# A change to a kernel

A Trainium2 kernel in raw Bass. Each change is traced through the code before it is run; then its result is given, and at the end why.

## The inputs

The reference program's inputs, by name, type and shape:

~~~text
x: float32 [6250, 256]
src: int32 [200000]
dst: int32 [200000]
L0_gnn_W: float32 [512, 256]
L0_gnn_b: float32 [256]
L0_mix_W_qkv: float32 [256, 768]
L0_mix_b_qkv: float32 [768]
L0_mix_W_out: float32 [256, 256]
L0_mix_b_out: float32 [256]
L0_ffn_router_w: float32 [8, 256]
L0_ffn_w1: float32 [8, 682, 256]
L0_ffn_w2: float32 [8, 256, 682]
L0_ffn_w3: float32 [8, 682, 256]
~~~

## The kernel

This version passes the check below. Parts that the changes do not touch are left out, as marked.

~~~python
import concourse.bass as bass
from concourse import mybir
from contextlib import ExitStack
P = 128
F32 = mybir.dt.float32
F16 = mybir.dt.float16
I32 = mybir.dt.int32
U32 = mybir.dt.uint32
ALU = mybir.AluOpType
ACT = mybir.ActivationFunctionType
AX = mybir.AxisListType
RMAX = bass.bass_isa.ReduceOp.max
NODES = 6250
C = 256
KC = C // P
TILES = -(-NODES // P)
NPAD = TILES * P
LAST = NODES - (TILES - 1) * P
EDGES = 200000
ET = -(-EDGES // P)
# ... lines 21 to 26 left out
EXP = 8
# ... lines 28 to 34 left out
BT = 4
# ... lines 36 to 41 left out
XS = 1024.0
TROW = 64
EPS_LN, EPS_DIV, EPS_NORM = 1e-5, 1e-7, 1e-12
TINY = 1e-30
RSQRT_MAGIC = float(0x5F3759DF)
# ... lines 47 to 66 left out
PAIRS = P // 2
# ... lines 68 to 70 left out
OH = 8
GI = PAIRS // OH
AD = 2 * TILES
XW = 2 * C + 2
# ... lines 75 to 77 left out
def some(n):
    return not (isinstance(n, int) and n == 0)
# ... lines 80 to 98 left out
def gnn_mix_moe(nc, x, srcT, dstT, dst_rows, Wg, bg, Wq, Wk, WvT, bq, bk, bv, Wo, bo, rwT, wT, outT):
    with ExitStack() as ctx:
# ... lines 101 to 128 left out
        adj = at("adj", [P, 2, TILES, P], F16, 34112)
# ... lines 130 to 133 left out
        xres = at("xres", [P, TILES, XW], F16, 86048)
        GROUP = EXP * 2 * WEXP
        xt = at("xt", [P, 2, BT, C], F32, GROUP)
        xnt = at("xnt", [P, 2, BT, C], F32, GROUP + 8192)
        neigh = at("neigh", [P, 2, BT, C], F32, GROUP + 16384)
        query = at("query", [P, BT, C], F32, GROUP + 24576)
        turned = at("turned", [P, BT, C], F32, GROUP + 28672)
        graph = at("graph", [P, BT, C], F32, GROUP + 32768)
        x2 = at("x2", [P, BT, C], F32, GROUP + 36864)
# ... lines 143 to 162 left out
        FIXED = GROUP + 50688
        wq_s = at("wq_s", [P, KC, C], F32, FIXED)
        wg_s = at("wg_s", [P, 2 * KC, C], F32, FIXED + 2048)
        mix = at("mix", [P, KC, C], F32, FIXED + 6144)
        wvo = at("wvo", [P, KC, C], F32, FIXED + 8192)
        bq_b = at("bq_b", [P, C], F32, FIXED + 10240)
        bg_b = at("bg_b", [P, C], F32, FIXED + 11264)
        co_b = at("co_b", [P, C], F32, FIXED + 12288)
        rw_s = at("rw_s", [P, KC, EXP], F32, FIXED + 13312)
        ident = at("ident", [P, P], F32, FIXED + 13376)
        ident_h = at("ident_h", [P, P], F16, FIXED + 13888)
        before = at("before", [P, P], F32, FIXED + 14144)
        ones = at("ones", [P, P], F32, FIXED + 14656)
        padrow = at("padrow", [P, XROW], F16, FIXED + 15168)
        lane = at("lane", [P, P], F16, FIXED + 16256)
        SMALL = FIXED + 16512
# ... lines 179 to 182 left out
        base = at("base", [P, TILES], F32, SMALL + 864)
        nodeid = at("nodeid", [P, BT * NODE_GROUPS], I32, SMALL + 1088)
        tab = at("tab", [P, 3, TROW], I32, SMALL + 1312)
        erow = at("erow", [P, 2 * C + 2], F16, SMALL + 2080)
        ehot = at("ehot", [P, P], F16, SMALL + 3136)
        esrc = at("esrc", [P, 1], I32, SMALL + 3392)
        edst = at("edst", [P, 1], I32, SMALL + 3424)
        edf = at("edf", [P, 1], F32, SMALL + 3456)
        sc = at("sc", [P, 96], F32, SMALL + 3488)
# ... lines 192 to 195 left out
        st = at("st", [P, 64], F32, SMALL + 4544)
# ... lines 197 to 199 left out
        held = at("held", [P, 8], F32, SMALL + 8992)
# ... lines 201 to 212 left out
        place = at("place", [P, BT, EXP], F32, SMALL + 6048)
# ... lines 214 to 226 left out
        def tiles4(a):
            return a.rearrange("p (t c) -> p t c", c=C)
# ... lines 229 to 244 left out
        ra, rb = by_tile_t[:, 0, :, :], by_tile_t[:, 1, :, :]
# ... lines 246 to 252 stand in the diff
        s_rng = sem("s_rng")
# ... lines 254 to 263 left out
        s_tile = sems("s_tile", 2)
        s_xi = sem("s_xi")
        s_xr = sem("s_xr")
# ... lines 267 to 302 left out
        s_mp = sem("s_mp")
        s_mix = sem("s_mix")
# ... lines 305 to 319 left out
        s_agg = sem("s_agg")
        s_nei = sem("s_nei")
        s_pool = sem("s_pool")
        s_sp = sem("s_sp")
        s_xs = sem("s_xs")
        s_xh = sem("s_xh")
        s_xd = sem("s_xd")
        s_query_psum = sem("s_query_psum")
        s_neigh_psum = sem("s_neigh_psum")
        s_query = sem("s_query")
        s_neigh_t = sem("s_neigh_t")
        s_square = sem("s_square")
        s_query_norm = sem("s_query_norm")
        s_graph_psum = sem("s_graph_psum")
        s_value_psum = sem("s_value_psum")
        s_value = sem("s_value")
        s_square_psum = sem("s_square_psum")
        s_square_t = sem("s_square_t")
        s_graph = sem("s_graph")
        s_graph_norm = sem("s_graph_norm")
        s_attn_psum = sem("s_attn_psum")
        s_x1 = sem("s_x1")
        s_stat = sem("s_stat")
        s_norm2 = sem("s_norm2")
        s_norm2_psum = sem("s_norm2_psum")
        s_norm2_t = sem("s_norm2_t")
# ... lines 346 to 351 left out
        s_slot = sem("s_slot")
# ... lines 353 to 363 left out
        s_turn = sem("s_turn")
# ... lines 365 to 370 stand in the diff
            n, k = divmod(c, 2 * KC * EXP // 2)
# ... lines 372 to 384 left out
        def pairs(n):
            return [(i, range(2 * i, min(2 * i + 2, n))) for i in range((n + 1) // 2)]
# ... lines 387 to 394 left out
        def key_tiles(r):
            half, which = divmod(r - 2, 2)
            tiles = ((mine_a, mine_b), (late_a, late_b))[half][which]
# ... lines 398 to 417 left out
        def _(sp):
# ... lines 419 to 449 left out
            def step(s, k, sizes):
                if n := sizes[0]:
                    sp.wait_ge(s_lnl, s + 1)
                    sp.dma_start(rows_of(XH, BT * s, n), xhb[k % 2][:, 0:n, :]).then_inc(s_xst[k % 2], 16)
                    sp.dma_start(xres[:, BT * s:BT * s + n, 0:2 * C], xhb[k % 2][:, 0:n, :]).then_inc(s_xst[k % 2], 16)
# ... lines 455 to 472 left out
            first_pass(step)
# ... lines 474 to 482 stand in the diff
                sp.dma_start(xnt[:, par, 0:n, :], rows_of(XT, BT * g, n)).then_inc(s_tile[par], 16)
# ... lines 484 to 693 left out
        def _(act):
# ... lines 695 to 720 left out
            def step(s, k, sizes):
# ... lines 722 to 750 left out
                if n := sizes[-1]:
                    o = BT * ((k - 1) % 2)
                    for i, tiles in pairs(n):
# ... lines 754 to 756 left out
                        for m in tiles:
                            last = act.activation(key2[o + m], bank[6 + i][:, (m % 2) * C:(m % 2) * C + C], ACT.Square,
                                                  accum_out=sc[:, 80 + o + m:81 + o + m])
# ... lines 760 to 764 left out
            act.activation(wvo[:, :, :].rearrange("p k c -> p (k c)"), bank[2][:, :], ACT.Copy).then_inc(s_wvc, 1)
            def split_high(c):
# ... lines 767 to 772 left out
                act.activation(split(c)[0], raw(c), ACT.Copy, scale=cst[:, n:n + 1]).then_inc(s_whi, 1)
# ... lines 774 to 784 left out
            def node_group(g, par, sums):
                n = tiles_in(g)
                for k in range(STEPS):
                    q, i = divmod(k, GI)
# ... lines 789 to 840 stand in the diff
# ... lines 841 to 843 left out
            def silu(i, a):
# ... lines 845 to 848 left out
                act.activation(sig[:, o:m], H1[a][:, 0:m - o], ACT.Silu, scale=cst[:, 3:4]).then_inc(s_sig[a], 1)
            def high(i, k, a):
                act.wait_ge(s_htp[a], i + 1)
                act.activation(hh[:, k % 2, 0, 3 * a:3 * a + 3, :], HTP[a][:, 0:HALF].rearrange("p (t n) -> p t n", n=P),
                               ACT.Copy).then_inc(s_hi[a], 1)
            def turn_input(i, k):
                act.wait_ge(s_xtp, i + 1)
                act.activation(xbt[:, k % 2, :], XTP[:, 0:C].bitcast(F16), ACT.Copy).then_inc(s_xt, 1)
# ... lines 857 to 868 left out
            for g in range(NODE_GROUPS):
# ... lines 870 to 873 left out
                act.activation(outs[:, g % 2, 0, 0:n], bank[2 * (g % 2)][:, 0:n], ACT.Copy).then_inc(s_outs[0], 1)
        @block.tensor
        def _(pe):
# ... lines 877 to 882 left out
            def build(t, i):
                pe.wait_ge(s_hot, GI * t + i + 1)
                if some(t) or i:
                    pe.wait_ge(s_adj, GI * t + i)
                for w in range(OH):
                    last = pe.matmul(AB[w // 4][:, (w % 4) * AD:(w % 4 + 1) * AD], hot[:, i % 2, w // 2, 0:P, w % 2],
# ... lines 889 to 915 stand in the diff
# ... lines 916 to 927 left out
                else:
                    tiles, _, _, n = key_tiles(r)
# ... lines 930 to 985 left out
            pe.drain().then_inc(s_zero, 1)
# ... lines 987 to 1003 left out
            for k in range(KC):
                for d in range(KC):
                    last = pe.matmul(bank[4][:, k * C:(k + 1) * C], kxs[:, d, k * P:(k + 1) * P], wvo[:, d, :],
                                     start=(d == 0), stop=(d == KC - 1))
            last.then_inc(s_mp, 1)
# ... lines 1009 to 1019 stand in the diff
                n = tiles_in(g)
                for k in range(STEPS):
                    q, i = divmod(k, GI)
                    t = BT * (g + 1) + q
# ... lines 1024 to 1095 stand in the diff
            node_groups(pe, node_group)
# ... lines 1097 to 1157 left out
            for g in range(NODE_GROUPS):
# ... lines 1159 to 1163 left out
                for c in range(KC):
                    for q in range(n):
                        last = pe.transpose(bank[2 * (g % 2) + c][:, q * P:(q + 1) * P],
                                            sums_in[:, g // 2 % 2, g % 2, q, c * P:(c + 1) * P], ident[:, :])
                last.then_inc(s_turn, 1)
        @block.vector
# ... lines 1170 to 1187 stand in the diff
            dve.wait_ge(s_const, 12)
            def ranges():
# ... lines 1190 to 1197 left out
                dve.drain().then_inc(s_mark, 1)
# ... lines 1199 to 1267 left out
            def range_table():
# ... lines 1269 to 1278 left out
                a, b_ = run
                for step in (1, 2, 4, 8, 16, 32):
# ... lines 1281 to 1283 left out
                    a, b_ = b_, a
                link()
# ... lines 1286 to 1291 stand in the diff
                if loads:
# ... lines 1293 to 1400 left out
            dve.drain().then_inc(s_ck, 1)
            first_pass(step)
            dve.tensor_reduce(sc[:, 0:3], wmx[:, :].rearrange("p (n t) -> p n t", n=3), AX.X, ALU.max)
            dve.drain().then_inc(s_nloc, 1)
            def weight_scales():
# ... lines 1406 to 1418 left out
                dve.drain().then_inc(s_cst, 1)
            def one_hots(t, i):
                dve.wait_ge(s_used, GI * t + i + 1)
                first = PAIRS * t + OH * i
                for o, n, key in ((0, P, key_b), (P, AD, key_a)):
                    by_two = (P, OH // 2, n, 2)
                    keys_ = key[:, ds(first, OH)].rearrange("p (w two) -> p w two", two=2)
# ... lines 1426 to 1448 stand in the diff
                n = chunk_weight(c)
                high, low = split(c)
                dve.scalar_tensor_tensor(out=low, in0=raw(c), scalar=cst[:, n:n + 1], in1=high,
                                         op0=ALU.mult, op1=ALU.subtract).then_inc(s_wlo, 1)
                if c == CHUNKS - 4:
# ... lines 1454 to 1459 stand in the diff
            one_hots(1, 0)
            weight_scales()
            dve.wait_ge(s_kx, TILES)
            dve.tensor_copy(kxs.rearrange("p k c -> p (k c)"), bank[0][:, :]).then_inc(s_kxs, 1)
# ... lines 1464 to 1485 left out
            dve.drain().then_inc(s_mix, 1)
            for k in range(STEPS):
                q, i = divmod(k, GI)
# ... lines 1489 to 1495 stand in the diff
                    neighbours(q, q, 0)
            def node_group(g, par, sums):
                n = tiles_in(g)
                bt = (P, n, EXP)
                for k in range(STEPS):
                    q, i = divmod(k, GI)
                    q1, i1 = divmod(k + 1, GI)
                    t = BT * (g + 1) + q1 + 1
# ... lines 1504 to 1541 stand in the diff
                        link()
                        dve.tensor_scalar(st[:, 36:44], st[:, 36:44], EPS_NORM, None, ALU.max)
                        link()
                        dve.reciprocal(st[:, 28:36], st[:, 36:44])
# ... lines 1546 to 1593 stand in the diff
                        for q_ in range(n):
                            dve.max(top[:, q_, :], logit[:, q_, :])
# ... lines 1596 to 1602 stand in the diff
                        dve.tensor_copy(two[:, :, 0:n].rearrange("p k q -> p q k"), idx8[:, 0:n, 0:2])
# ... lines 1604 to 1610 left out
                        for q_ in range(n):
                            link()
# ... lines 1613 to 1619 stand in the diff
# ... lines 1620 to 1627 left out
                        for j in range(2):
# ... lines 1629 to 1637 stand in the diff
                            dve.tensor_tensor(where[:, j, 0:n, :], pick[:, j, 0:n, :], place[:, 0:n, :], ALU.mult)
# ... lines 1639 to 1643 left out
                        dve.drain().then_inc(s_slot, 1)
                    if k < sums and i == GI - 1:
                        neighbours(BT * (g + 1) + q, q, 1 - par)
# ... lines 1647 to 1653 stand in the diff
            link()
            dve.tensor_scalar(c8[2].bitcast(I32), c8[1].bitcast(I32), 0x7FFFFFFF - (P - 1), None, ALU.bitwise_and)
# ... lines 1656 to 1660 left out
            a, b_ = c8[5], c8[6]
            for step_ in (1, 2, 4):
# ... lines 1663 to 1665 left out
                a, b_ = b_, a
# ... lines 1667 to 1754 left out
~~~

## The check

Each version is built for the chip and then run in the instruction-level simulator with its race detector on. The run must end, and the outputs must be finite and agree with the reference within bounds. A version can fail by a data race, a semaphore race, a deadlock, NaN or inf, wrong values, a read of memory that it has not written, or a refusal by the build. The simulator fills memory that was never written with NaN and refuses most reads of bytes that still belong to an earlier tile. The race detector takes semaphore waits and drains, with what follows from them, as order. Queue order serves between TensorE's matmuls and transposes, except in the row-tile case below; on another engine it does not order a compute instruction's write after an earlier compute instruction's read, whatever the distance. It also counts as data races, when nothing orders them, two engines on one PSUM bank and 32-partition quadrant, reads included; two matmuls from different row tiles of one tiling mode into one bank and quadrant; and two Pool instructions in which different Q7 cores both read or both write the same 16 partitions, the cores being counted from each operand's start partition. A wait on an engine's compute instruction covers its earlier compute instructions. Most reads of SBUF or PSUM bytes last written under another tensor's name are refused, padding included.

## Change 1, to the kernel above

~~~diff
--- before.py
+++ after.py
@@ -246,7 +246,8 @@
         rloc, rall = rng[:, 100:100 + 2 * TILES], rng[:, 200:200 + 2 * TILES]
         run = [rng[:, 300 + 64 * i:300 + 64 * i + TILES] for i in range(2)]
         bank = [ctx.enter_context(nc.psum_tensor(f"bank{i}", [P, 512], F32)) for i in range(8)]
-        PQ, PT, PR, AG, AB = bank[0:2], bank[2:4], bank[4], bank[5], bank[6:8]
+        PQ, PT, AG, AB = bank[0:2], bank[2:4], bank[4:6], bank[6:8]
+        PR = bank[6][:, OH // 2 * AD:512]
         H1, H3, HTP, XTP, YP = bank[0:2], bank[2:4], bank[4:6], bank[6], bank[7]
         s_wld = sem("s_wld")
         s_bo = sem("s_bo")
@@ -365,6 +366,8 @@
         s_outs = sems("s_outs", 2)
         block = ctx.enter_context(nc.Block())
         ds = bass.ds
+        def halves_of(n):
+            return [(j, range(2 * j, min(2 * j + 2, n))) for j in range((n + 1) // 2)]
         def rows_of(t, first, n):
             return t[ds(first * P, n * P), :].rearrange("(t p) c -> p t c", p=P)
         def raw(c):
@@ -474,9 +477,9 @@
             def load_nodes(g, par):
                 n = tiles_in(g)
                 if not isinstance(g, int) or g > 1:
-                    sp.wait_ge(s_norm2, g - 1)
+                    sp.wait_ge(s_norm2, 2 * (g - 1))
                     sp.sem_inc(s_sp, 1)
-                    sp.wait_ge(s_value_psum, g - 1)
+                    sp.wait_ge(s_value_psum, 2 * (g - 1))
                     sp.sem_inc(s_sp, 1)
                     sp.wait_ge(s_x1st[par], 8 * (g - par))
                 sp.dma_start(xt[:, par, 0:n, :], rows_of(x, BT * g, n)).then_inc(s_tile[par], 16)
@@ -789,52 +792,49 @@
                     t = BT * (g + 1) + q + 1
                     if k < sums and not (isinstance(t, int) and t >= TILES):
                         adjacency(t, q + 1, i)
-                    if k == 1:
-                        act.wait_ge(s_neigh_psum, g + 1)
-                        for j, tiles in pairs(n):
-                            last = act.activation(turned[:, 2 * j:2 * j + len(tiles), :],
-                                                  PT[j][:, 0:len(tiles) * C].rearrange("p (t c) -> p t c", c=C), ACT.Copy)
-                        last.then_inc(s_neigh_t, 1)
-                    if k == 2:
-                        act.wait_ge(s_query, g + 1)
-                    if k in (2, 3):
-                        for m in range(2 * (k - 2), min(2 * (k - 1), n)):
-                            act.activation(query[:, m, :], query[:, m, :], ACT.Square, accum_out=st[:, m:m + 1])
-                    if k == 3:
-                        act.drain().then_inc(s_square, 1)
-                    if k in (4, 5):
-                        for m in range(2 * (k - 4), min(2 * (k - 3), n)):
-                            act.activation(x2[:, m, :], query[:, m, :], ACT.Square, accum_out=st[:, 4 + m:5 + m])
-                    if k == 5:
+                    for j, tiles in halves_of(n):
+                        both = slice(tiles[0], tiles[-1] + 1)
+                        a, b_ = tiles[0], tiles[-1]
+                        if k == 2 + 2 * j:
+                            act.wait_ge(s_neigh_psum, 2 * g + j + 1)
+                            act.activation(turned[:, both, :], PT[j][:, 0:len(tiles) * C].rearrange("p (t c) -> p t c", c=C), ACT.Copy)\
+                                .then_inc(s_neigh_t, 1)
+                        if k == 4 + 2 * j:
+                            act.wait_ge(s_query, 2 * g + j + 1)
+                            act.activation(query[:, a, :], query[:, a, :], ACT.Square, accum_out=st[:, a:a + 1])
+                        if k == 5 + 2 * j:
+                            if b_ > a:
+                                act.activation(query[:, b_, :], query[:, b_, :], ACT.Square, accum_out=st[:, b_:b_ + 1])
+                            act.drain().then_inc(s_square, 1)
+                        if k == 6 + 2 * j:
+                            for m in tiles:
+                                act.activation(x2[:, m, :], query[:, m, :], ACT.Square, accum_out=st[:, 4 + m:5 + m])
+                        if k == 8 + 2 * j:
+                            act.wait_ge(s_graph, 2 * g + j + 1)
+                            act.activation(graph[:, both, :], graph[:, both, :], ACT.Relu)
+                            act.drain()
+                        if k == 9 + j:
+                            act.wait_ge(s_square_psum, 2 * g + j + 1)
+                            act.activation(turned[:, both, :], PT[j][:, 0:len(tiles) * C].rearrange("p (t c) -> p t c", c=C), ACT.Copy)\
+                                .then_inc(s_square_t, 1)
+                        if k == 9 + 2 * j:
+                            for m in tiles:
+                                act.activation(x2[:, m, :], graph[:, m, :], ACT.Square, accum_out=st[:, 8 + m:9 + m])
+                        if k == 22 + j:
+                            act.wait_ge(s_stat, g + 1)
+                            for m in tiles:
+                                act.activation(x2[:, m, :], xt[:, par, m, :], ACT.Identity,
+                                               scale=st[:, 16 + m:17 + m], bias=st[:, 20 + m:21 + m])
+                            act.drain().then_inc(s_norm2, 1)
+                    if k == 8:
                         act.drain().then_inc(s_query_norm, 1)
-                    if k == 6:
-                        act.wait_ge(s_square_psum, g + 1)
-                        for j, tiles in pairs(n):
-                            last = act.activation(turned[:, 2 * j:2 * j + len(tiles), :],
-                                                  PT[j][:, 0:len(tiles) * C].rearrange("p (t c) -> p t c", c=C), ACT.Copy)
-                        last.then_inc(s_square_t, 1)
-                    if k == 7:
-                        act.wait_ge(s_graph, g + 1)
-                        act.activation(graph[:, 0:n, :], graph[:, 0:n, :], ACT.Relu)
-                        act.drain()
-                    if k in (8, 9):
-                        for m in range(2 * (k - 8), min(2 * (k - 7), n)):
-                            act.activation(x2[:, m, :], graph[:, m, :], ACT.Square, accum_out=st[:, 8 + m:9 + m])
-                    if k == 9:
+                    if k == 11:
                         act.drain().then_inc(s_graph_norm, 1)
-                    if k == 18:
-                        act.wait_ge(s_stat, g + 1)
-                    if k in (18, 19):
-                        for m in range(2 * (k - 18), min(2 * (k - 17), n)):
-                            act.activation(x2[:, m, :], xt[:, par, m, :], ACT.Identity,
-                                           scale=st[:, 16 + m:17 + m], bias=st[:, 20 + m:21 + m])
-                    if k == 19:
-                        act.drain().then_inc(s_norm2, 1)
-                    if k == 20:
+                    if k == 24:
                         if not isinstance(g, int) or g > 1:
                             act.wait_ge(s_scat[par], 2 * BT * 8 * (g - par))
                         act.activation(xrow[:, par, 0:n, 0:C], x2[:, 0:n, :], ACT.Copy, scale=XS).then_inc(s_high, 1)
-                    if k == 25:
+                    if k == 29:
                         act.wait_ge(s_less, g + 1)
                         act.activation(ex[:, 0:n, :], less[:, 0:n, :], ACT.Exp).then_inc(s_exp, 1)
             node_groups(act, node_group)
@@ -889,27 +889,30 @@
                                      hot[:, i % 2, w // 2, P:P + AD, w % 2],
                                      start=True, stop=True)
                 last.then_inc(s_used, 1)
-            def gather_sum(t, q, i):
+            def gather_sum(t, q, i, extra):
+                A = AG[q % 2]
                 if i == 0:
-                    pe.wait_ge(s_nei, t + 1)
+                    if some(t):
+                        pe.wait_ge(s_nei, t)
                     pe.wait_ge(s_adj, GI * t + GI)
                 for a in range(TILES * i // GI, TILES * (i + 1) // GI):
-                    pe.matmul(AG[:, 0:C], adj[:, q % 2, a, :], xres[:, a, 0:C], start=(a == 0), stop=False, skip_group_check=True)
-                    pe.matmul(AG[:, 0:C + 1], adj[:, q % 2, a, :], xres[:, a, C:2 * C + 1], start=False, stop=(a == TILES - 1),
-                              skip_group_check=True)
+                    pe.matmul(A[:, 0:C], adj[:, q % 2, a, :], xres[:, a, 0:C], start=(a == 0), stop=False, skip_group_check=True)
+                    last = pe.matmul(A[:, 0:C + 1], adj[:, q % 2, a, :], xres[:, a, C:2 * C + 1], start=False,
+                                     stop=(a == TILES - 1), skip_group_check=True)
+                if i == GI - 1:
+                    last.then_inc(s_agg, 1)
                 if i == 0:
-                    n = pe.value_load(tab[0:1, 1, ds(t, 1)], min_val=0, max_val=ET)
-                    with pe.If(n > 0):
-                        done = pe.value_load(tab[0:1, 2, ds(t, 1)], min_val=0, max_val=ET * TILES)
-                        with pe.Fori(0, n) as k:
-                            pe.wait_ge(s_xr, (done + k) * 16 + 16)
-                            pe.wait_ge(s_xh, done + k + 1)
-                            pe.matmul(AG[:, 0:C], ehot[:, :], erow[:, 0:C], start=False, stop=False,
-                                      skip_group_check=True)
-                            pe.matmul(AG[:, 0:C + 1], ehot[:, :], erow[:, C:2 * C + 1], start=False, stop=False,
-                                      skip_group_check=True).then_inc(s_xd, 1)
-                if i == GI - 1:
-                    pe.drain().then_inc(s_agg, 1)
+                    with pe.If(extra > 0):
+                        n = pe.value_load(tab[0:1, 1, ds(t, 1)], min_val=0, max_val=ET)
+                        with pe.If(n > 0):
+                            done = pe.value_load(tab[0:1, 2, ds(t, 1)], min_val=0, max_val=ET * TILES)
+                            with pe.Fori(0, n) as k:
+                                pe.wait_ge(s_xr, (done + k) * 16 + 16)
+                                pe.wait_ge(s_xh, done + k + 1)
+                                pe.matmul(A[:, 0:C], ehot[:, :], erow[:, 0:C], start=False, stop=False,
+                                          skip_group_check=True)
+                                pe.matmul(A[:, 0:C + 1], ehot[:, :], erow[:, C:2 * C + 1], start=False, stop=False,
+                                          skip_group_check=True).then_inc(s_xd, 1)
             def round_(s, r):
                 a, b_ = round_banks(s)
                 if r == 0:
@@ -1009,11 +1012,13 @@
             pe.wait_ge(s_xst[0], 48 * 7)
             pe.wait_ge(s_xst[1], 48 * 6)
             pe.wait_ge(s_tab, 1)
+            extra = pe.value_load(tab[0:1, 0, TROW - 1:TROW], min_val=0, max_val=1)
             for q in range(BT):
+                if q == 1:
+                    pe.wait_ge(s_mix, 1)
                 for i in range(GI):
                     build(q + 1, i)
-                    gather_sum(q, q, i)
-            pe.wait_ge(s_mix, 1)
+                    gather_sum(q, q, i, extra)
             def half(q):
                 return slice((q % 2) * C, (q % 2) * C + C)
             def node_group(g, par, sums):
@@ -1024,72 +1029,86 @@
                     if k < sums:
                         if not (isinstance(t, int) and t + 1 >= TILES):
                             build(t + 1, i)
-                        gather_sum(t, q, i)
+                        gather_sum(t, q, i, extra)
                     if k == 0:
-                        pe.wait_ge(s_nei, BT * g + n + 1)
+                        pe.wait_ge(s_x1, g)
+                        pe.wait_ge(s_norm2_t, g)
+                        pe.wait_ge(s_tile[par], 16 * (g - par) + 32)
+                    if k < min(BT, n):
+                        for c in range(KC):
+                            last = pe.matmul(PQ[k // 2][:, half(k)], xnt[:, par, k, c * P:(c + 1) * P], wq_s[:, c, :],
+                                             start=(c == 0), stop=(c == KC - 1))
+                        if k % 2 or k == n - 1:
+                            last.then_inc(s_query_psum, 1)
+                        pe.wait_ge(s_nei, BT * g + k + 2)
+                        for c in range(KC):
+                            o = (k % 2) * C + c * P
+                            last = pe.transpose(PT[k // 2][:, o:o + P], neigh[:, par, k, c * P:(c + 1) * P], ident[:, :])
+                        if k % 2 or k == n - 1:
+                            last.then_inc(s_neigh_psum, 1)
+                    if 4 <= k < 4 + n:
+                        m = k - 4
+                        if m % 2 == 0:
+                            pe.wait_ge(s_neigh_t, 2 * g + m // 2 + 1)
+                            pe.wait_ge(s_query, 2 * g + m // 2 + 1)
+                        for c in range(2 * KC):
+                            lhs = xnt[:, par, m, c * P:(c + 1) * P] if c < KC else turned[:, m, (c - KC) * P:(c - KC + 1) * P]
+                            last = pe.matmul(PQ[m // 2][:, half(m)], lhs, wg_s[:, c, :], start=(c == 0), stop=(c == 2 * KC - 1))
+                        if m % 2 or m == n - 1:
+                            last.then_inc(s_graph_psum, 1)
+                    if 8 <= k < 8 + n:
+                        m = k - 8
+                        if m % 2 == 0:
+                            pe.wait_ge(s_graph, 2 * g + m // 2 + 1)
+                        for c in range(KC):
+                            last = pe.matmul(PQ[m // 2][:, half(m)], xnt[:, par, m, c * P:(c + 1) * P], wvo[:, c, :],
+                                             start=(c == 0), stop=(c == KC - 1))
+                        if m % 2 or m == n - 1:
+                            last.then_inc(s_value_psum, 1)
+                    if k in (8, 9):
+                        for j, tiles in halves_of(n):
+                            if j == k - 8:
+                                pe.wait_ge(s_square, 2 * g + j + 1)
+                                for m in tiles:
+                                    for c in range(KC):
+                                        o = (m % 2) * C + c * P
+                                        last = pe.transpose(PT[j][:, o:o + P], query[:, m, c * P:(c + 1) * P], ident[:, :])
+                                last.then_inc(s_square_psum, 1)
+                    if 12 <= k < 12 + n:
+                        m = k - 12
+                        if m % 2 == 0:
+                            pe.wait_ge(s_square_t, 2 * g + m // 2 + 1)
+                            pe.wait_ge(s_value, 2 * g + m // 2 + 1)
+                        for c in range(KC):
+                            last = pe.matmul(PQ[m // 2][:, half(m)], turned[:, m, c * P:(c + 1) * P], mix[:, c, :],
+                                             start=(c == 0), stop=(c == KC - 1))
+                        if m % 2 or m == n - 1:
+                            last.then_inc(s_attn_psum, 1)
+                    if k in (23, 24):
+                        for j, tiles in halves_of(n):
+                            if j == k - 23:
+                                pe.wait_ge(s_norm2, 2 * g + j + 1)
+                                for m in tiles:
+                                    for c in range(KC):
+                                        o = (m % 2) * C + c * P
+                                        last = pe.transpose(PT[j][:, o:o + P], x2[:, m, c * P:(c + 1) * P], ident[:, :])
+                                last.then_inc(s_norm2_psum, 1)
+                    if k == 26:
+                        pe.wait_ge(s_norm2_t, g + 1)
                         pe.wait_ge(s_slot, g)
-                        pe.wait_ge(s_tile[par], 16 * (g - par) + 32)
-                        for q in range(n):
+                        for q_ in range(n):
                             for c in range(KC):
-                                last = pe.matmul(PQ[q // 2][:, half(q)], xnt[:, par, q, c * P:(c + 1) * P], wq_s[:, c, :],
-                                                 start=(c == 0), stop=(c == KC - 1))
-                        last.then_inc(s_query_psum, 1)
-                        for q in range(n):
-                            for c in range(KC):
-                                o = (q % 2) * C + c * P
-                                last = pe.transpose(PT[q // 2][:, o:o + P], neigh[:, par, q, c * P:(c + 1) * P], ident[:, :])
-                        last.then_inc(s_neigh_psum, 1)
-                    if k == 4:
-                        pe.wait_ge(s_neigh_t, g + 1)
-                        pe.wait_ge(s_query, g + 1)
-                        for q in range(n):
-                            for c in range(2 * KC):
-                                lhs = xnt[:, par, q, c * P:(c + 1) * P] if c < KC else turned[:, q, (c - KC) * P:(c - KC + 1) * P]
-                                last = pe.matmul(PQ[q // 2][:, half(q)], lhs, wg_s[:, c, :], start=(c == 0), stop=(c == 2 * KC - 1))
-                        last.then_inc(s_graph_psum, 1)
-                        pe.wait_ge(s_square, g + 1)
-                        for q in range(n):
-                            for c in range(KC):
-                                o = (q % 2) * C + c * P
-                                last = pe.transpose(PT[q // 2][:, o:o + P], query[:, q, c * P:(c + 1) * P], ident[:, :])
-                        last.then_inc(s_square_psum, 1)
-                    if k == 8:
-                        pe.wait_ge(s_graph, g + 1)
-                        for q in range(n):
-                            for c in range(KC):
-                                last = pe.matmul(PQ[q // 2][:, half(q)], xnt[:, par, q, c * P:(c + 1) * P], wvo[:, c, :],
-                                                 start=(c == 0), stop=(c == KC - 1))
-                        last.then_inc(s_value_psum, 1)
-                    if k == 11:
-                        pe.wait_ge(s_square_t, g + 1)
-                        pe.wait_ge(s_value, g + 1)
-                        for q in range(n):
-                            for c in range(KC):
-                                last = pe.matmul(PQ[q // 2][:, half(q)], turned[:, q, c * P:(c + 1) * P], mix[:, c, :],
-                                                 start=(c == 0), stop=(c == KC - 1))
-                        last.then_inc(s_attn_psum, 1)
-                    if k == 20:
-                        pe.wait_ge(s_norm2, g + 1)
-                        for q in range(n):
-                            for c in range(KC):
-                                o = (q % 2) * C + c * P
-                                last = pe.transpose(PT[q // 2][:, o:o + P], x2[:, q, c * P:(c + 1) * P], ident[:, :])
-                        last.then_inc(s_norm2_psum, 1)
-                    if k == 23:
-                        pe.wait_ge(s_norm2_t, g + 1)
-                        for q in range(n):
-                            for c in range(KC):
-                                last = pe.matmul(PR[:, q * EXP:(q + 1) * EXP], turned[:, q, c * P:(c + 1) * P], rw_s[:, c, :],
+                                last = pe.matmul(PR[:, q_ * EXP:(q_ + 1) * EXP], turned[:, q_, c * P:(c + 1) * P], rw_s[:, c, :],
                                                  start=(c == 0), stop=(c == KC - 1))
                         last.then_inc(s_logits, 1)
-                    if k == 27:
+                    if k == 30:
                         pe.wait_ge(s_mask, g + 1)
                         rows_ = LAST if isinstance(g, int) and g == NODE_GROUPS - 1 else P
-                        o = PR[:, 64:64 + n * EXP]
+                        o = PR[:, 32:32 + n * EXP]
                         pe.matmul(o, before[0:rows_, :], mask[0:rows_, 0:n, :].rearrange("p q e -> p (q e)"), start=True, stop=False)
                         last = pe.matmul(o, ones[:, :], tally[:, 0:n, :].rearrange("p q e -> p (q e)"), start=False, stop=True)
                         if rows_ == LAST:
-                            o = PR[:, 128:128 + EXP]
+                            o = PR[:, 64:64 + EXP]
                             pe.matmul(o, ones[0:LAST, :], mask[0:LAST, 0, :], start=True, stop=False)
                             last = pe.matmul(o, ones[:, :], tally[:, 0, :], start=False, stop=True)
                         last.then_inc(s_rank, 1)
@@ -1170,18 +1189,18 @@
         def _(dve):
             def link(_=None):
                 dve.drain()
+            def refine(y, v, t):
+                link()
+                dve.tensor_tensor(t, y, y, ALU.mult)
+                link()
+                dve.scalar_tensor_tensor(out=t, in0=t, scalar=-0.5, in1=v, op0=ALU.mult, op1=ALU.mult)
+                link()
+                dve.scalar_tensor_tensor(out=y, in0=t, scalar=1.5, in1=y, op0=ALU.add, op1=ALU.mult)
             def rsqrt(y, v, t):
                 link()
                 dve.tensor_scalar(y.bitcast(I32), v.bitcast(I32), -0.5, RSQRT_MAGIC, ALU.mult, ALU.add)
                 for _ in range(3):
-                    link()
-                    dve.tensor_tensor(t, y, y, ALU.mult)
-                    link()
-                    dve.tensor_tensor(t, t, v, ALU.mult)
-                    link()
-                    dve.tensor_scalar(t, t, -0.5, 1.5, ALU.mult, ALU.add)
-                    link()
-                    dve.tensor_tensor(y, y, t, ALU.mult)
+                    refine(y, v, t)
                 link()
             dve.sem_inc(s_zero, 1)
             dve.memset(tab[:, :, :], 0)
@@ -1286,6 +1305,7 @@
                 dve.tensor_tensor(a, a, rall[:, 0:TILES], ALU.subtract)
                 link()
                 dve.tensor_copy(tab[:, 2, 0:TILES], a)
+                dve.tensor_copy(tab[:, 0, TROW - 1:TROW], held[:, 3:4])
                 dve.drain().then_inc(s_tab, 1)
             def step(s, k, sizes):
                 loads = not isinstance(s, int) or 2 * s < 3 * LOADS
@@ -1426,23 +1446,25 @@
                     last = dve.tensor_tensor(hot[:, i % 2, :, o:o + n, :], count[:, None, o:o + n, :].broadcast_to(by_two),
                                              keys_[:, :, None, :].broadcast_to(by_two), ALU.is_equal)
                 last.then_inc(s_hot, 1)
-            def one_hots_extra(t):
-                n = dve.value_load(tab[0:1, 1, ds(t, 1)], min_val=0, max_val=ET)
-                with dve.If(n > 0):
-                    done = dve.value_load(tab[0:1, 2, ds(t, 1)], min_val=0, max_val=ET * TILES)
-                    with dve.Fori(0, n) as k:
-                        dve.wait_ge(s_xs, done + k + 1)
-                        dve.wait_ge(s_xd, done + k + 1)
-                        dve.tensor_scalar(edf[:, :], edst[:, :], base[:, ds(t, 1)], None, ALU.subtract)
-                        dve.drain()
-                        dve.tensor_scalar(ehot[:, :], lane[:, :], edf[:, 0:1], None, ALU.is_equal).then_inc(s_xh, 1)
+            def one_hots_extra(t, extra):
+                with dve.If(extra > 0):
+                    n = dve.value_load(tab[0:1, 1, ds(t, 1)], min_val=0, max_val=ET)
+                    with dve.If(n > 0):
+                        done = dve.value_load(tab[0:1, 2, ds(t, 1)], min_val=0, max_val=ET * TILES)
+                        with dve.Fori(0, n) as k:
+                            dve.wait_ge(s_xs, done + k + 1)
+                            dve.wait_ge(s_xd, done + k + 1)
+                            dve.tensor_scalar(edf[:, :], edst[:, :], base[:, ds(t, 1)], None, ALU.subtract)
+                            dve.drain()
+                            dve.tensor_scalar(ehot[:, :], lane[:, :], edf[:, 0:1], None, ALU.is_equal).then_inc(s_xh, 1)
             def neighbours(t, q, par):
+                A = AG[q % 2]
                 dve.wait_ge(s_agg, t + 1)
-                dve.tensor_scalar(sc[:, 34:35], AG[:, C:C + 1], 1.0, None, ALU.max)
+                dve.tensor_scalar(sc[:, 34:35], A[:, C:C + 1], 1.0, None, ALU.max)
                 link()
                 dve.reciprocal(sc[:, 35:36], sc[:, 34:35])
                 link()
-                dve.tensor_scalar(neigh[:, par, q, :], AG[:, 0:C], sc[:, 35:36], 1.0 / XS, ALU.mult, ALU.mult)\
+                dve.tensor_scalar(neigh[:, par, q, :], A[:, 0:C], sc[:, 35:36], 1.0 / XS, ALU.mult, ALU.mult)\
                     .then_inc(s_nei, 1)
             def split_low(c):
                 dve.wait_ge(s_whi, c + 1)
@@ -1454,6 +1476,7 @@
                     link()
                     dve.memset(wst[:, 0:EXP * C], 0.0).then_inc(s_wz, 1)
             extra_flag()
+            extra = dve.value_load(tab[0:1, 0, TROW - 1:TROW], min_val=0, max_val=1)
             dve.wait_ge(s_const, 20)
             for i in range(GI):
                 one_hots(0, i)
@@ -1489,7 +1512,7 @@
                 q1, i1 = divmod(k + 1, GI)
                 one_hots(q1 + 1, i1)
                 if i == 0:
-                    one_hots_extra(q)
+                    one_hots_extra(q, extra)
                 if k < CHUNKS:
                     split_low(k)
                 if i == GI - 1:
@@ -1504,38 +1527,56 @@
                     if k < sums and not (isinstance(t, int) and t >= TILES):
                         one_hots(t, i1)
                     if k < sums and i == 0:
-                        one_hots_extra(BT * (g + 1) + q)
+                        one_hots_extra(BT * (g + 1) + q, extra)
                     if k == 1:
-                        dve.wait_ge(s_query_psum, g + 1)
-                        for j, tiles in pairs(n):
-                            m = len(tiles)
-                            last = dve.tensor_tensor(query[:, 2 * j:2 * j + m, :], tiles4(PQ[j][:, 0:m * C]),
-                                                     bq_b[:, None, :].broadcast_to((P, m, C)), ALU.add)
-                        last.then_inc(s_query, 1)
-                    if k == 6:
-                        dve.wait_ge(s_graph_psum, g + 1)
-                        for j, tiles in pairs(n):
-                            m = len(tiles)
-                            last = dve.tensor_tensor(graph[:, 2 * j:2 * j + m, :], tiles4(PQ[j][:, 0:m * C]),
-                                                     bg_b[:, None, :].broadcast_to((P, m, C)), ALU.add)
-                        last.then_inc(s_graph, 1)
-                    if k == 9:
-                        dve.wait_ge(s_value_psum, g + 1)
-                        for j, tiles in pairs(n):
-                            m = len(tiles)
-                            dve.tensor_tensor(xt[:, par, 2 * j:2 * j + m, :], tiles4(PQ[j][:, 0:m * C]),
-                                              xt[:, par, 2 * j:2 * j + m, :], ALU.add)
-                        dve.drain().then_inc(s_value, 1)
-                    if k == 10:
-                        dve.tensor_tensor(xt[:, par, 0:n, :], xt[:, par, 0:n, :], co_b[:, None, :].broadcast_to((P, n, C)), ALU.add)
-                    if k == 11:
+                        dve.wait_ge(s_tile[par], 16 * (g - par) + 32)
+                    for j, tiles in halves_of(n):
+                        m = len(tiles)
+                        both = slice(2 * j, 2 * j + m)
+                        bias = (P, m, C)
+                        if k == 1 + j:
+                            dve.tensor_tensor(xt[:, par, both, :], xt[:, par, both, :], co_b[:, None, :].broadcast_to(bias), ALU.add)
+                        if k == 3 + 2 * j:
+                            dve.wait_ge(s_query_psum, 2 * g + j + 1)
+                            dve.tensor_tensor(query[:, both, :], tiles4(PQ[j][:, 0:m * C]), bq_b[:, None, :].broadcast_to(bias),
+                                              ALU.add).then_inc(s_query, 1)
+                        if k == 7 + 2 * j:
+                            dve.wait_ge(s_graph_psum, 2 * g + j + 1)
+                            dve.tensor_tensor(graph[:, both, :], tiles4(PQ[j][:, 0:m * C]), bg_b[:, None, :].broadcast_to(bias),
+                                              ALU.add).then_inc(s_graph, 1)
+                        if k == 11 + 2 * j:
+                            dve.wait_ge(s_value_psum, 2 * g + j + 1)
+                            dve.tensor_tensor(xt[:, par, both, :], tiles4(PQ[j][:, 0:m * C]), xt[:, par, both, :], ALU.add)
+                            dve.drain().then_inc(s_value, 1)
+                        if k == 16 + j:
+                            for q_ in tiles:
+                                dve.scalar_tensor_tensor(out=xt[:, par, q_, :], in0=graph[:, q_, :], scalar=st[:, 32 + q_:33 + q_],
+                                                         in1=xt[:, par, q_, :], op0=ALU.mult, op1=ALU.add)
+                            link()
+                        if k == 18 + j:
+                            dve.wait_ge(s_attn_psum, 2 * g + j + 1)
+                            for q_ in tiles:
+                                dve.scalar_tensor_tensor(out=xt[:, par, q_, :], in0=PQ[j][:, (q_ % 2) * C:(q_ % 2) * C + C],
+                                                         scalar=st[:, 24 + q_:25 + q_], in1=xt[:, par, q_, :],
+                                                         op0=ALU.mult, op1=ALU.add)
+                    if k == 12:
                         dve.wait_ge(s_query_norm, g + 1)
+                        dve.tensor_scalar(st[:, 24:24 + n], st[:, 0:n], EPS_DIV, None, ALU.add)
+                        link()
+                        dve.reciprocal(st[:, 24:24 + n], st[:, 24:24 + n])
+                        link()
+                    y, v, t_ = st[:, 36:44], st[:, 28:36], st[:, 44:52]
+                    if k == 14:
                         dve.wait_ge(s_graph_norm, g + 1)
-                        dve.tensor_scalar(st[:, 24:24 + n], st[:, 0:n], EPS_DIV, None, ALU.add)
-                        dve.tensor_scalar(st[:, 28:36], st[:, 4:12], TINY, None, ALU.max)
-                        link()
-                        dve.reciprocal(st[:, 24:24 + n], st[:, 24:24 + n])
-                        rsqrt(st[:, 36:44], st[:, 28:36], st[:, 44:52])
+                        dve.tensor_scalar(v, st[:, 4:12], TINY, None, ALU.max)
+                        link()
+                        dve.tensor_scalar(y.bitcast(I32), v.bitcast(I32), -0.5, RSQRT_MAGIC, ALU.mult, ALU.add)
+                        refine(y, v, t_)
+                        link()
+                    if k == 15:
+                        for _ in range(2):
+                            refine(y, v, t_)
+                        link()
                         dve.tensor_tensor(st[:, 36:44], st[:, 36:44], st[:, 28:36], ALU.mult)
                         link()
                         dve.tensor_tensor(st[:, 36:36 + n], st[:, 36:36 + n], st[:, 24:24 + n], ALU.mult)
@@ -1546,48 +1587,35 @@
                         link()
                         dve.tensor_tensor(st[:, 24:24 + n], st[:, 24:24 + n], st[:, 28:28 + n], ALU.mult)
                         link()
-                    if k in (12, 13):
-                        for q_ in range(2 * (k - 12), min(2 * (k - 11), n)):
-                            dve.scalar_tensor_tensor(out=xt[:, par, q_, :], in0=graph[:, q_, :], scalar=st[:, 32 + q_:33 + q_],
-                                                     in1=xt[:, par, q_, :], op0=ALU.mult, op1=ALU.add)
-                        link()
-                    if k == 14:
-                        dve.wait_ge(s_attn_psum, g + 1)
-                    if k in (14, 15):
-                        for q_ in range(2 * (k - 14), min(2 * (k - 13), n)):
-                            dve.scalar_tensor_tensor(out=xt[:, par, q_, :], in0=PQ[q_ // 2][:, (q_ % 2) * C:(q_ % 2) * C + C],
-                                                            scalar=st[:, 24 + q_:25 + q_], in1=xt[:, par, q_, :],
-                                                            op0=ALU.mult, op1=ALU.add)
-                    if k == 15:
+                    if k == 19:
                         dve.drain().then_inc(s_x1, 1)
-                    if k == 16:
-                        sts = sc[:, 40:64].rearrange("p (t s) -> p t s", s=6)
-                        mv = sc[:, 64:72].rearrange("p (t s) -> p t s", s=2)
+                    sts = sc[:, 40:64].rearrange("p (t s) -> p t s", s=6)
+                    mv = sc[:, 64:72].rearrange("p (t s) -> p t s", s=2)
+                    if k == 20:
                         for q_ in range(n):
                             dve.bn_stats(sts[:, q_, :], xt[:, par, q_, :])
                         link()
-                    if k == 17:
-                        sts = sc[:, 40:64].rearrange("p (t s) -> p t s", s=6)
-                        mv = sc[:, 64:72].rearrange("p (t s) -> p t s", s=2)
+                    y, v, t_ = st[:, 16:16 + n], st[:, 52:52 + n], st[:, 56:56 + n]
+                    if k == 21:
                         for q_ in range(n):
                             dve.bn_aggr(mv[:, q_, :], sts[:, q_, :])
                         link()
-                        dve.tensor_scalar(st[:, 52:52 + n], mv[:, 0:n, 1], EPS_LN, None, ALU.add)
-                        rsqrt(st[:, 16:16 + n], st[:, 52:52 + n], st[:, 56:56 + n])
+                        dve.tensor_scalar(v, mv[:, 0:n, 1], EPS_LN, None, ALU.add)
+                        rsqrt(y, v, t_)
                         dve.scalar_tensor_tensor(out=st[:, 20:20 + n], in0=mv[:, 0:n, 0], scalar=-1.0, in1=st[:, 16:16 + n],
                                                  op0=ALU.mult, op1=ALU.mult).then_inc(s_stat, 1)
-                    if k == 21:
-                        dve.wait_ge(s_norm2_psum, g + 1)
-                        for j, tiles in pairs(n):
+                    if k == 25:
+                        for j, tiles in halves_of(n):
                             m = len(tiles)
+                            dve.wait_ge(s_norm2_psum, 2 * g + j + 1)
                             last = dve.tensor_copy(turned[:, 2 * j:2 * j + m, :], tiles4(PT[j][:, 0:m * C]))
                         last.then_inc(s_norm2_t, 1)
-                    if k == 22:
+                    if k == 26:
                         dve.wait_ge(s_high, g + 1)
                         dve.scalar_tensor_tensor(out=xrow[:, par, 0:n, C:2 * C], in0=x2[:, 0:n, :], scalar=XS,
                                                  in1=xrow[:, par, 0:n, 0:C], op0=ALU.mult, op1=ALU.subtract)
                         dve.tensor_copy(xrow[:, par, 0:n, ID_AT:ID_AT + 2].bitcast(I32), nodeid[:, ds(BT * g, n), None])
-                    if k == 24:
+                    if k == 28:
                         dve.wait_ge(s_logits, g + 1)
                         dve.tensor_copy(logit[:, 0:n, :], PR[:, 0:n * EXP].rearrange("p (q e) -> p q e", e=EXP))
                         link()
@@ -1596,7 +1624,7 @@
                         link()
                         dve.tensor_tensor(less[:, 0:n, :], top[:, 0:n, :], top[:, 0:n, 0:1].broadcast_to(bt), ALU.subtract)\
                             .then_inc(s_less, 1)
-                    if k == 25:
+                    if k == 29:
                         for q_ in range(n):
                             dve.max_index(idx8[:, q_, :], top[:, q_, :], logit[:, q_, :])
                         link()
@@ -1613,7 +1641,7 @@
                             to = tally[:, q_ + 1, :] if q_ + 1 < n else total[:, :]
                             dve.tensor_tensor(to, tally[:, q_, :], mask[:, q_, :], ALU.add)
                         dve.drain().then_inc(s_mask, 1)
-                    if k == 28:
+                    if k == 30:
                         dve.wait_ge(s_exp, g + 1)
                         dve.tensor_reduce(cnt[:, 0:n], ex[:, 0:n, :], AX.X, ALU.add)
                         dve.tensor_tensor(cnt[:, 4:4 + n], ex[:, 0:n, 0], ex[:, 0:n, 1], ALU.add)
@@ -1629,9 +1657,9 @@
                             dve.tensor_tensor(where[:, j, 0:n, :], pick[:, j, 0:n, :], ex[:, 0:n, j:j + 1].broadcast_to(bt), ALU.mult)
                         link()
                         dve.tensor_tensor(xrow[:, par, 0:n, GATES_AT:ID_AT].bitcast(F32), where[:, 0, 0:n, :], where[:, 1, 0:n, :], ALU.add)
-                    if k == 30:
+                    if k == 31:
                         dve.wait_ge(s_rank, g + 1)
-                        dve.tensor_tensor(place[:, 0:n, :], PR[:, 64:64 + n * EXP].rearrange("p (q e) -> p q e", e=EXP),
+                        dve.tensor_tensor(place[:, 0:n, :], PR[:, 32:32 + n * EXP].rearrange("p (q e) -> p q e", e=EXP),
                                           offs8[:, None, :].broadcast_to(bt), ALU.add)
                         link()
                         for j in range(2):
@@ -1647,7 +1675,7 @@
             node_groups(dve, node_group)
             c8 = [cnt[:, EXP * j:EXP * (j + 1)] for j in range(8)]
             be = (P, EXP, BLOCKS)
-            dve.tensor_copy(c8[0], PR[:, 128:128 + EXP])
+            dve.tensor_copy(c8[0], PR[:, 64:64 + EXP])
             link()
             dve.tensor_tensor(padi[:, :], c8[0], offs8[:, :], ALU.add)
             dve.tensor_scalar(c8[1].bitcast(I32), c8[0], float(P - 1), None, ALU.add)
~~~

### Trace

1. Hunks in order.
- Banks: `AG` becomes `bank[4:6]`, and `PR` becomes `bank[6][:, OH // 2 * AD:512]`. `AB` stays at `bank[6:8]`.
- `halves_of` is new. `load_nodes` waits are doubled for `s_norm2` and `s_value_psum`.
- ACT `node_group`: work is split in halves of two tiles and step numbers move. Buffers are `turned`, `query`, `x2`, `graph`, `st`.
- PE `gather_sum`: two banks, `s_nei` wait lowered by one, drain replaced by an increment on the last matmul, an `extra` branch added.
- PE prologue: value load of `tab[0, 0, 63]`, `s_mix` wait moved.
- PE `node_group`: work is split by tile and half. PR columns are now 0, 32 and 64.
- DVE: `refine`, a flag copy into `tab`, `one_hots_extra`, `neighbours`, halved work, PR reads at the new columns.

2. Sizes. `TILES` = ceil(6250/128) = 49, so `AD` = 98 and `OH // 2 * AD` = 392. PR is 120 columns of bank 6. The columns used are 0:32 (logits), 32:64 (rank) and 64:72 (last count), so they fit. `GI` = 64/8 = 8. With `q, i = divmod(k, GI)` and four tiles a group, a full group has 32 steps.

3. AG with two banks. The old wait `s_nei >= t + 1` on one bank implies one initial increment plus one per finished tile. The new `pe.wait_ge(s_nei, t)` therefore means tile t-2 has been read, and tile t uses bank `AG[q % 2]`, last used by t-2. For t = 2 it waits for 2, which is the initial one plus tile 0. `pe.wait_ge(s_nei, BT * g + k + 2)` at g = 0, k = 0 also asks for 2, so `neigh` of tile 0 is written. Both counts agree.

4. Does the increment for `s_agg` cover the extra edges? The extra matmuls are issued at i = 0 and the increment sits on the last matmul at i = 7. Matmuls complete in program order, and a wait on an engine's compute instruction covers its earlier compute instructions. Dropping the drain is closed by `last.then_inc(s_agg, 1)`.

5. Half counts. A full group gives two increments each of `s_query_psum`, `s_neigh_psum`, `s_graph`, `s_value_psum` and `s_norm2`. Waits are `2 * g + j + 1`. `load_nodes` for g waits for `2 * (g - 1)`, that is groups 0 to g-2, matching the old `g - 1`. The last group has one tile (49 = 12·4 + 1), so `halves_of(1)` gives only j = 0 and nothing waits for a missing second half.

6. Does `turned` get overwritten too early? ACT writes the squared half j at k = 9 + j after `s_square_psum`, which PE increments at k = 8 and 9, after the graph matmuls of k = 4 to 7 that read `turned`. DVE overwrites `turned` at k = 25 after `s_norm2_psum`, behind the attention matmuls on PE. Order holds.

7. `PQ` and `PT` reuse. At k = 0 PE waits `s_x1 >= g` and `s_norm2_t >= g`, so the last DVE reads of the previous group are finished. Graph matmuls follow `s_query`, value matmuls follow `s_graph`, attention matmuls follow `s_value`. Each bank is released by its own half.

8. The flag. `dve.tensor_copy(tab[:, 0, TROW - 1:TROW], held[:, 3:4])` is followed by a drain with `s_tab`, and PE waits `s_tab` before its load. Who writes `held[:, 3:4]` is left out. The early `co_b` addition to `xt` follows `dve.wait_ge(s_tile[par], ...)`.

9. PR in bank 6. Who else is on that bank? In `build`, `pe.matmul(AB[w // 4][:, (w % 4) * AD:...` writes columns 0:392 of bank 6 for w = 0 to 3. The columns are disjoint from PR, but the bank and all four quadrants are the same. The Trainium skill's PSUM page says that two engines on one bank and quadrant collide even at disjoint columns.

10. DVE's reads of PR. At k = 28 DVE runs `one_hots`, then `dve.wait_ge(s_logits, g + 1)` and `dve.tensor_copy(logit[:, 0:n, :], PR[:, 0:n * EXP]...)`. Can PE be in `build` at that time? PE issues the logits at k = 26. No line after it at k = 27, 28 or 29 waits for `logit`; the next wait tied to it is `s_mask` at k = 30.

11. Does the one-hot handshake order them? At step k DVE produces the keys for step k + 1 (`q1, i1 = divmod(k + 1, GI)`). PE's build at k = 29 needs `s_hot` for keys made at DVE step 28, issued before the PR copy in DVE's program. When that increment has arrived PE may write bank 6 while DVE is still waiting or copying. The other wait, `s_adj`, follows the previous build's adjacency and is not a release by DVE. DVE's own wait, `s_used` in `one_hots` at step 28, reaches builds already issued and cannot order the later build at k = 29 after the copy.

12. With numbers: g = 0, k = 28 gives q = 3, i = 4; keys at DVE step 28 are for tile 8, i = 5. PE at k = 29 has t = 7 and calls `build(8, 5)`, waiting for `s_hot >= 8·8 + 6 = 70`. DVE's 70th increment comes from that `one_hots(8, 5)`, before the copy. Nothing puts the copy before the build. `sums` is set in a left-out line, but tiles 4 to 7 must be gathered in group 0 because group 1's first steps wait `s_nei >= 6` and up, and only later steps of group 1 would produce further tiles; so `k < sums` holds here.

13. The second read, at k = 31 from `PR[:, 32:32 + n * EXP]`, is similar. PE increments `s_rank` at k = 30, goes on to `build` at k = 31, whose keys come from DVE step 30, and writes bank 6 with no wait for the `place` read. ACT's reads of `AB` in `adjacency` are in left-out lines, so a collision of ACT with PE's logits at k = 26 or with DVE's copies is not needed for the verdict.

14. Data effects of sharing. `start=True` clears the written bits of the whole bank, but each `build` matmul is a group by itself, and no build falls between the two matmuls of a PR group. Values would hold if the accesses were ordered.

15. Ranking. No wait cycle, missing writer or illegal operand appears in the printed lines. The unordered pair is PE's `build` writing bank 6 against DVE's read of PR, met already in group 0 at about step 28 and unordered on every schedule. The forecast is a data race by PSUM bank conflict.

Verdict before the run: it fails with a data race (chance of passing: 4 in 100).

### Result

The version failed with a data race.

~~~text
PsumBankConflict: PSUM bank conflict (core 0): DVE READ(bank4) and the earlier PE WRITE(bank4) both use PSUM bank 4, partitions 0-31, and nothing orders them: the earlier instruction is PE instruction #701 and engine DVE is only synchronized with PE instructions through #681.
Prior Instruction I-4823 :  PE Matmult out=[dt.float32@bank4_set:[[512, 128], [1, 257]]] in=[dt.float16@xres_65_set+2826:[[25186, 128], [1, 257]], dt.float16@adj_60_set+640:[[12544, 128], [1, 128]]] start_tensor_calc=False stop_tensor_calc=False tile_size=(128, 128) tile_position=(0, 0) 
Current Instruction I-12736 : DVE TensorScalarPtr wait:S[s_mp]>=1 out=[dt.float32@mix_95_set:[[512, 128], [1, 256]]] in=[dt.float32@query_69_set+512:[[1024, 128], [1, 256]], dt.float32@sc_119_set:[[96, 128], [1, 1]], dt.float32@bank4_set:[[512, 128], [1, 256]]] op0=AluOpType.mult reverse0=False op1=AluOpType.add reverse1=False apply_transpose=False is_tensor_scalar_addr=False is_scalar_tensor_tensor=True is_tensor_tensor_scan=False negate_second_output=False 
~~~

## Trying a fix

DVE, behind `s_mp`, reads bank 4 into `mix`. PE Matmult I-4823 writes 257 columns of bank 4 from `xres` offset 2826, which is 5 * 514 + 256: the `a = 5` matmul of `gather_sum(0, 0, 0, extra)`. DVE is synchronized only through PE #681, not #701. `AG = bank[4:6]` put tile 0 into bank 4, while the `s_mix` wait stands at `q == 1`. That wait must precede the first gather; after `build(1, 0)` it holds back no increment DVE needs. The same slip is PR in bank 6, steps 10 to 13. `PQ[1]` is idle from `s_x1` until the next group's step 2, where `s_slot` must release it.

~~~diff
--- before.py
+++ after.py
@@ -248,5 +248,5 @@
         bank = [ctx.enter_context(nc.psum_tensor(f"bank{i}", [P, 512], F32)) for i in range(8)]
         PQ, PT, AG, AB = bank[0:2], bank[2:4], bank[4:6], bank[6:8]
-        PR = bank[6][:, OH // 2 * AD:512]
+        PR = bank[1]
         H1, H3, HTP, XTP, YP = bank[0:2], bank[2:4], bank[4:6], bank[6], bank[7]
         s_wld = sem("s_wld")
@@ -1015,8 +1015,8 @@
             extra = pe.value_load(tab[0:1, 0, TROW - 1:TROW], min_val=0, max_val=1)
             for q in range(BT):
-                if q == 1:
-                    pe.wait_ge(s_mix, 1)
                 for i in range(GI):
                     build(q + 1, i)
+                    if q == 0 and i == 0:
+                        pe.wait_ge(s_mix, 1)
                     gather_sum(q, q, i, extra)
             def half(q):
@@ -1035,4 +1035,6 @@
                         pe.wait_ge(s_norm2_t, g)
                         pe.wait_ge(s_tile[par], 16 * (g - par) + 32)
+                    if k == 2:
+                        pe.wait_ge(s_slot, g)
                     if k < min(BT, n):
                         for c in range(KC):
@@ -1096,5 +1098,4 @@
                     if k == 26:
                         pe.wait_ge(s_norm2_t, g + 1)
-                        pe.wait_ge(s_slot, g)
                         for q_ in range(n):
                             for c in range(KC):
~~~

The drain behind `s_mix` follows DVE's bank 4 read, so the first gather comes after it. Logits enter bank 1 after `s_norm2_t`, which follows DVE's attention reads; `s_slot` follows the `place` read and now precedes the next write of `PQ[1]`. No wait cycle appears: DVE's step 31 needs nothing from PE's next step 2. The remaining risk is the last count, read after the groups: PE's expert work in `H1` likely depends on it, through left-out lines. Chance of passing: 77 in 100.

The patched version passed the check.

The run confirms the two cures together. Neither was tested alone, so the fault over PR is recounted from code, not shown by a message; the patched version was not run on a chip. The patch cures the fault and gives up the overlap of tile 0's first gather with the `mix` work. "That wait must precede the first gather" holds only while q = 0 takes bank 4: `AG = (bank[5], bank[4])` is another place to mend.

## Why change 1 failed

The deciding rule is in the check's description and the Trainium skill's PSUM page: two engines may not be unordered on one bank and quadrant. Before the change `AG` was `bank[5]` alone, and `bank[4]` was `PR`, first written in `node_group` after the `s_mix` wait. A chip could be harmed, depending on timing: by a collision, or by `start=(a == 0)` overwriting the product.

The trace in hindsight. The data race came, but by another pair, so the forecast missed the reported cause. Step 15 decided it: its "The unordered pair is PE's `build` writing bank 6 against DVE's read of PR" is false as the only pair, since the reported one stands in the prologue, before any group, and is met first.

Step 1 listed the moved `s_mix` wait, yet no later step tested it; step 3 checked reuse between tiles, not what bank 4 held before tile 0.

Steps 9 to 13 stand in the code: `s_hot` 70 recounts, and no printed line orders those `build` writes after DVE's PR reads. No run shows that second fault; the patched version lacks it through `PR = bank[1]` and the earlier `s_slot` wait. Step 12 inferred the value of `sums`, which a left-out line sets, from the `s_nei` waits, and that inference holds.

To carry over. When a change gives an accumulator a second PSUM bank, check which bank the first trip takes, what that bank held before, and whether its last use by another engine is ordered before that trip, not only before the next one.
